# A change to a kernel

A Trainium2 kernel in raw Bass. Each change is traced through the code before it is run; then its result is given, and at the end why.

## The inputs

From the reference program:

~~~python
kernel_name = 'mk_conv_attn_hybrid_d2_conv_nchw256_r4_bcb2ce'
~~~

The reference program's inputs, by name, type and shape:

~~~text
x: float32 [16, 64, 16, 16]
L0_conv_w0: float32 [64, 64, 1, 1]
L0_conv_b0: float32 [64]
L0_conv_w1: float32 [128, 16, 3, 3]
L0_conv_b1: float32 [128]
L0_conv_w2: float32 [64, 32, 1, 1]
L0_conv_b2: float32 [64]
L0_conv_w3: float32 [128, 32, 1, 1]
L0_conv_b3: float32 [128]
L0_conv_weight: float32 [64, 64]
L1_attn_fc_w: float32 [64, 64]
L1_attn_fc_b: float32 [64]
L1_attn_score_w: float32 [64]
L1_ffn_Wr: float32 [64, 8]
L1_ffn_br: float32 [8]
L1_ffn_W1: float32 [8, 64, 64]
L1_ffn_b1: float32 [8, 64]
L1_ffn_g1: float32 [8, 64]
L1_ffn_be1: float32 [8, 64]
L1_ffn_m1: float32 [8, 64]
L1_ffn_v1: float32 [8, 64]
L1_ffn_W2: float32 [8, 64, 64]
L1_ffn_b2: float32 [8, 64]
L1_ffn_g2: float32 [8, 64]
L1_ffn_be2: float32 [8, 64]
L1_ffn_m2: float32 [8, 64]
L1_ffn_v2: float32 [8, 64]
L1_ffn_Wo: float32 [8, 64, 64]
L1_ffn_bo: float32 [8, 64]
~~~

## The kernel

This version passes the check below. Parts that the changes do not touch are left out, as marked.

~~~python
from contextlib import ExitStack
import concourse.bass as bass
from concourse import mybir
ALU = mybir.AluOpType
ACT = mybir.ActivationFunctionType
F32 = mybir.dt.float32
F32R = mybir.dt.float32r
AX_X, AX_XY = mybir.AxisListType.X, mybir.AxisListType.XY
P = 128
B, C, S = 16, 64, 16
PIX = S * S
HALF_PIX = PIX // 2
PAIRS = B // 2
NK = 2
PK = PAIRS // NK
# ... lines 16 to 20 left out
E, HID = 8, 64
EP = E // 2
Q = 2
STRIP = 32
NQ = 4
STRIPS = NQ
PQ = PAIRS // NQ
BQ = B // NQ
# ... lines 29 to 31 left out
COLS = dict(
    gn1=P, w0=P, b0=1, gn2=P, b1=2, ident=P, gn3=P, gna=C, w2=2 * C, b2=1, w3=4 * P, weight=2 * C,
    fc=P, fcb=1, score=2, wr=E, br=Q * E, ffn1=EP * P, ffn2=EP * P, ffo=EP * C,
    bn=5 * 3 * EP, swap=2 * P, ident2=C, centre=P,
)
ROW_COLS = dict(sel=Q * EP * P, bo=Q * P)
def columns(cols=COLS):
    at, out = 0, {}
    for name, n in cols.items():
        out[name] = (at, at + n)
# ... lines 42 to 60 stand in the diff
    row_where, n_rows = columns(ROW_COLS)
    n_early = where["b1"][1]
    x_pairs = x.rearrange("(b h) c y x -> b (h c) (y x)", h=2)
    out_pairs = out.rearrange("(b h) c y x -> b (h c) (y x)", h=2)
    with ExitStack() as ctx:
        def sb(name, shape, dt=F32):
            return ctx.enter_context(nc.sbuf_tensor(name, shape, dt))
# ... lines 68 to 70 left out
        def w(name, rows=P):
            a, b = where[name]
            return par[0:rows, a:b]
        row_par = sb("row_par", [STRIPS * STRIP, n_rows])
        def r_(name, strip=0):
            a, b = row_where[name]
            return row_par[strip * STRIP:(strip + 1) * STRIP, a:b]
        xin = sb("xin", [P, PAIRS, PIX])
        xnorm = sb("xnorm", [P, PAIRS, PIX])
        act0 = sb("act0", [P, PAIRS, PIX])
        norm0 = sb("norm0", [P, PAIRS, PIX])
        pad = sb("pad", [P, PAIRS, PAD, PAD])
        y = sb("y", [P, B, PIX])
        x1 = sb("x1", [P, PAIRS, PIX])
# ... lines 85 to 90 stand in the diff
        def by_quarter(t):
            return t[:].rearrange("p (k i) n -> p k (i n)", k=NQ)
        hch = by_quarter(xnorm)
        qch = by_quarter(act0)
        xn2 = hn
# ... lines 96 to 110 left out
        wb = sb("wb", [P, Q, EP, P])
        minus_half = sb("minus_half", [P, 32])
        warm = sb("warm", [P, 512], mybir.dt.bfloat16)
# ... lines 114 to 124 left out
                return t.rearrange("p (a b c) -> p a b c", a=dims[0], b=dims[1])
            return t
        bank = [ctx.enter_context(nc.psum_tensor(f"bank{i}", [P, 512], F32)) for i in range(8)]
# ... lines 128 to 139 stand in the diff
            "early_params_loaded", "params_loaded", "conv1_w_loaded", "rows_loaded", "out_stored")
        x_loaded = [sem(f"x_loaded_{n}") for n in range(PAIRS // 2)]
        vector_done = sem("vector_done")
# ... lines 143 to 145 left out
        rstd_ready = sem("rstd_ready")
        stats_ready = sem("stats_ready")
        pads_zeroed, consts_ready, warm_ready, ones_ready = sem_list("pads_zeroed", "consts_ready", "warm_ready", "ones_ready")
        spread1_ready = sem("spread1_ready")
        scales_folded = sem("scales_folded")
        xnorm_ready, conv0_done, act0_ready = sem_list("xnorm_ready", "conv0_done", "act0_ready")
        pad_ready, conv1_done, y_ready = sem_list("pad_ready", "conv1_done", "y_ready")
        window_tanh_ready = sem("window_tanh_ready")
        y_squared = sem("y_squared")
        gn3_shift_ready, y_normalised, gated_y_ready = sem_list("gn3_shift_ready", "y_normalised", "gated_y_ready")
        outconv_done, gn4_shift_ready, x_scaled, x1_ready = sem_list("outconv_done", "gn4_shift_ready", "x_scaled", "x1_ready")
# ... lines 157 to 163 stand in the diff
        xs_ready = sem("xs_ready")
        logits_ready, wexp_ready, wt_ready = sem_list("logits_ready", "wexp_ready", "wt_ready")
        spread_done, wb_ready = sem_list("spread_done", "wb_ready")
        z1_done, h1_ready, h1_by_dve, z2_done = sem_list("z1_done", "h1_ready", "h1_by_dve", "z2_done")
        h2_ready = sem("h2_ready")
        weighed = sem("weighed")
        mlp_done, res_ready = sem_list("mlp_done", "res_ready")
        def positions(names, without=()):
            found = [s for s in ORDER if s[0] in names and s not in without]
            return {s: i + 1 for i, s in enumerate(found)}
        SMALL_AT = positions({"gn1", "gn2", "s1row", "s2row", "gn3", "w2", "gna", "w3", "gn4", "score", "logits", "wt", "wb"}, {("wb", 1)})
        given = positions({"gn1", "gn2", "gn3", "win", "gna", "wan", "gn4"})
# ... lines 176 to 182 stand in the diff
                at += 1
                VAR_AT[part, k] = at
                var_tiles[part, k] = (f"{part}v{k}", rows, cols)
        def rstd(name):
            n, rows, cols = var_tiles[name]
            return tile(n + "r", rows, cols)
        def pairs_of(k):
            return slice(k * PQ, (k + 1) * PQ)
        def by_pixel_half(t, k):
            return t[:, pairs_of(k), :].rearrange("p i (q n) -> p q i n", q=Q)
        def flat(bank_):
            return bank_[:].rearrange("p (q i n) -> p q i n", q=Q, i=PQ)
        def image(k, i):
            return bank[CHAIN[k]][:, i * PIX:(i + 1) * PIX]
        def tokens(k):
            return bank[CHAIN[k]][:].rearrange("p (b c) -> p b c", c=C)
        def merged(t, k):
            return t[:, k].rearrange("p q b c -> p (q b) c")
# ... lines 201 to 204 left out
        def context_at(k, q, t):
            return 2 * (k * BQ + t - 1) + q + 1
# ... lines 207 to 209 left out
        def _(sp):
            for n in range(PAIRS // 2):
                pairs = slice(2 * n, 2 * n + 2)
                sp.dma_start(xin[:, pairs, :], x_pairs[pairs].rearrange("b p n -> p b n")).then_inc(x_loaded[n], 16)
# ... lines 214 to 217 left out
            for k in range(NQ):
                sp.wait_ge(res_ready, k + 1)
                sp.dma_start(out_pairs[pairs_of(k)].rearrange("b p n -> p b n"), res[:, pairs_of(k), :]).then_inc(out_stored, 16)
            sp.wait_ge(out_stored, 16 * NQ)
        @block.gpsimd
        def _(pool):
            G = nc.gpsimd
            def power(name):
                n, rows, cols = var_tiles[name]
                pool.wait_ge(var_ready, VAR_AT[name])
                G.tensor_tensor(rstd(name), tile(n, rows, cols), minus_half[0:rows, 0:cols], ALU.pow).then_inc(rstd_ready, 1)
            G.memset(warm[:], 0.0).then_inc(warm_ready, 1)
            G.memset(minus_half[:], -0.5).then_inc(consts_ready, 1)
            G.memset(ones[:], 1.0).then_inc(ones_ready, 1)
            for k in range(NK):
                G.memset(pad[:, k * PK:(k + 1) * PK], 0.0).then_inc(pads_zeroed, 1)
            pool.wait_ge(consts_ready, 1)
            for name, k in ORDER:
# ... lines 236 to 241 left out
                elif name in ("ln1", "ln2"):
                    power((name, k))
        @block.scalar
        def _(act):
# ... lines 246 to 256 stand in the diff
                A.activation(y[:, 2 * u:2 * u + 2, :], bank[CONV1[k][2 * j + h]][:].rearrange("p (b n) -> p b n", b=2),
                             ACT.Silu, bias=w("b1")[:, j:j + 1]).then_inc(y_ready, 1)
            def square_sums(u):
# ... lines 260 to 264 left out
            def window_tanh(k):
                act.wait_ge(small_free, SMALL_AT["w2", k])
                A.activation(tile(f"wth{k}", C, BQ * WIN), tile(f"wh{k}", C, BQ * WIN), ACT.Tanh).then_inc(window_tanh_ready, 1)
            def normalise_y(k):
                act.wait_ge(gn3_shift_ready, k + 1)
                r, nb = rstd(("gn3", k)), tile(f"gn3v{k}nb", P, BQ)
                for b in range(BQ):
                    img = y[:, k * BQ + b, :]
                    A.activation(img, img, ACT.Identity, bias=nb[:, b:b + 1], scale=r[:, b:b + 1]).then_inc(y_normalised, 1)
            def scale_residual(k):
                act.wait_ge(gn4_shift_ready, k + 1)
                r, nb = rstd(("gn4", k)), tile(f"gn4v{k}nb", P, PQ)
                for i in range(PQ):
                    A.activation(x1[:, k * PQ + i, :], image(k, i), ACT.Identity, bias=nb[:, i:i + 1],
                                 scale=r[:, i:i + 1]).then_inc(x_scaled, 1)
            def radix_tanh(k):
                act.wait_ge(small_ready, SMALL_AT["w3", k])
                A.activation(tile(f"wt{k}", P, BQ * WIN), bank[SMALL][:, 0:BQ * WIN], ACT.Tanh, scale=0.5).then_inc(small_free, 1)
# ... lines 283 to 288 stand in the diff
            def fc_tanh(n):
                act.wait_ge(fc_done, n + 1)
                A.activation(qch[:, n, :], bank[CHAIN[n]][:], ACT.Tanh, bias=w("fcb")).then_inc(qch_ready, 1)
            def attention_exps(k):
                act.wait_ge(exps_in, k + 1)
# ... lines 294 to 300 stand in the diff
            def spread_first_scales():
                act.wait_ge(scales_folded, 1)
                for v in range(2):
                    for e in range(EP):
                        A.activation(spread1[:, v, e, :], w("ident"), ACT.Copy,
                                     scale=tile("bns", P, 3 * EP)[:, v * EP + e:v * EP + e + 1]).then_inc(spread1_ready, 1)
            def relu1(m):
# ... lines 308 to 311 left out
                for h in range(2):
                    if (m, h) not in ON_DVE:
                        col = h * EP + e
                        A.activation(h1[(2 * m + h) % 4][:], bank[Z1[h]][:], ACT.Relu,
                                     bias=tile("bnb", P, 3 * EP)[:, col:col + 1]).then_inc(h1_ready, 1)
            def relu2(m):
                act.wait_ge(z2_done, m + 1)
                col = 2 * EP + units[2 * m][1]
                for h in range(2):
                    A.activation(held[2 * m + h], bank[Z2[h]][:], ACT.Relu,
                                 bias=tile("bnb", P, 3 * EP)[:, col:col + 1]).then_inc(h2_ready, 1)
            def route():
                act.wait_ge(logits_ready, 1)
                A.activation(tile("wexp", P, Q * E), tile("lg", P, Q * E), ACT.Exp).then_inc(wexp_ready, 1)
            def weights_copy(q):
# ... lines 327 to 333 stand in the diff
            act.wait_ge(early_params_loaded, 16)
            for name, k in ORDER:
                if name in stages:
# ... lines 337 to 340 left out
        def _(dve):
# ... lines 342 to 347 left out
            def each(t, rows, n, width):
                return t.rearrange("p (b o) -> p b o", o=1).broadcast_to([rows, n, width])
            def group_finish(name, n, rows=P):
# ... lines 351 to 356 left out
                V.scalar_tensor_tensor(tile(t, rows, n), ms[:, 1, :], EPS, sq, ALU.add, ALU.subtract).then_inc(var_ready, 1)
            def group_shift(name, n, rows=P, signal=None, unit=1.0):
                t, _, _ = var_tiles[name]
                dve.wait_ge(rstd_ready, VAR_AT[name])
                ins = V.scalar_tensor_tensor(tile(t + "nb", rows, n), tile(t + "ms", rows, 2, n)[:, 0, :], -unit, rstd(name), ALU.mult, ALU.mult)
                if signal is None:
                    step(ins)
                else:
                    ins.then_inc(signal, 1)
                    dve.wait_ge(signal, name[1] + 1)
                return rstd(name), tile(t + "nb", rows, n)
            def channel_stats(name, source, n, arrived=None):
                t, _, _ = var_tiles[name]
                raw = tile(t + "raw", P, n, 6)
                for i in range(n):
                    if arrived is not None:
                        arrived(i)
                    ins = V.bn_stats(raw[:, i, :], source(i))
                step(ins)
                parts = raw.rearrange("p n (a t) -> p n a t", a=2)
                V.scalar_tensor_tensor(parts[:, :, :, 0], parts[:, :, :, 1], float(HALF_PIX), parts[:, :, :, 1],
                                       ALU.mult, ALU.mult).then_inc(stats_ready, 1)
            def moments_finish(name, n):
                t, _, _ = var_tiles[name]
                ms, sq = tile(t + "ms", P, 2, n), tile(t + "sq", P, n)
                sums = bank[SMALL][:, 0:6 * n].rearrange("p (n a t) -> p n a t", n=n, a=2)
                dve.wait_ge(small_ready, SMALL_AT[name])
                V.tensor_reduce(ms[:, 0, :], sums[:, :, :, 1], AX_X, ALU.add)
                V.tensor_reduce(ms[:, 1, :], sums[:, :, :, 0:3:2], AX_XY, ALU.add).then_inc(small_free, 1)
                dve.wait_ge(small_free, SMALL_AT[name])
                step(V.scalar_tensor_tensor(sq, ms[:, 0, :], float(HALF_PIX) ** 2, ms[:, 0, :], ALU.mult, ALU.mult))
# ... lines 388 to 408 stand in the diff
                dve.wait_ge(params_loaded, 16)
                bn = w("bn").rearrange("p (a e) -> p a e", a=5)
                V.tensor_scalar(tile("bnvv0", P, 3 * EP), bn[:, 4, :], BN_EPS, None, ALU.add).then_inc(var_ready, 1)
            def fold_weights():
                bn = w("bn").rearrange("p (a e) -> p a e", a=5)
# ... lines 414 to 421 left out
                V.tensor_tensor(bnb, bnb, bn[:, 2, :], ALU.add).then_inc(scales_folded, 1)
                V.tensor_scalar(b2half[:], w("b2", C), 0.5, None, ALU.mult)
                w3 = w("w3", C + 1).rearrange("p (a s m) -> p a s m", a=2, s=2)
# ... lines 425 to 432 left out
            def scale_first_layer():
                dve.wait_ge(small_ready, SMALL_AT["s1row", 0])
                V.tensor_tensor(f1s[:].rearrange("p e m -> p (e m)"), w("ffn1"), bank[SMALL][:], ALU.mult).then_inc(small_free, 1)
            def scale_second_layer():
                dve.wait_ge(small_ready, SMALL_AT["s2row", 0])
                V.tensor_tensor(f2s[:].rearrange("p v e m -> p (v e m)"), w("ffn2"), bank[SMALL][:], ALU.mult).then_inc(small_free, 1)
# ... lines 439 to 452 left out
            def window_in(k):
                r, nb = group_shift(("gn3", k), BQ, signal=gn3_shift_ready)
# ... lines 455 to 462 left out
            def window_norm_stats(k):
# ... lines 464 to 468 left out
                V.tensor_reduce(tile(f"wr{k}", C, 2 * BQ), wa.rearrange("p a (b n) -> p (a b) n", n=WIN), AX_X,
                                ALU.add).then_inc(stats_ready, 1)
            def window_normalise(k):
                r, nb = group_shift(("gna", k), BQ, C)
# ... lines 473 to 475 left out
                V.tensor_tensor(an, an, each(nb, C, BQ, WIN), ALU.add).then_inc(stats_ready, 1)
            def gate_y(k):
                g = tile(f"gate{k}", P, BQ * 2, S)
                dve.wait_ge(small_free, SMALL_AT["w3", k])
# ... lines 480 to 483 left out
                V.tensor_tensor(yk, yk, g.rearrange("p n (o x) -> p n o x", o=1).broadcast_to([P, BQ * 2, 8, S]),
                                ALU.mult).then_inc(gated_y_ready, 1)
            def gn4_stats(k):
                channel_stats(("gn4", k), lambda i: image(k, i), PQ, lambda i: dve.wait_ge(outconv_done, k + 1))
            def residual1(k):
                group_shift(("gn4", k), PQ, signal=gn4_shift_ready, unit=HALF_PIX)
                for i in range(PQ):
                    dve.wait_ge(x_scaled, PQ * k + i + 1)
                    V.tensor_tensor(x1[:, k * PQ + i, :], x1[:, k * PQ + i, :], xin[:, k * PQ + i, :], ALU.add).then_inc(x1_ready, 1)
            def layer_norm_stats(name, n):
                dve.wait_ge(square_ready if name == "ln1" else square2_ready, n + 1)
                sq = tile(f"{name}sq{n}", P, Q * BQ)
                step(V.tensor_reduce(sq, merged(square, n), AX_X, ALU.add))
# ... lines 497 to 503 stand in the diff
                e = bank[SMALL][:, 0:Q * BQ].rearrange("p (q b) -> p q b", q=Q)
                for q in range(Q):
                    ins = V.tensor_tensor_scan(runmax[:, q, t0 + 1:t1 + 1], tile("lowest", P, BQ), e[:, q], runmax[:, q, t0:t0 + 1], ALU.max, ALU.max)
# ... lines 507 to 523 left out
            def scan_context(k):
                a_ = tile(f"coefa{k}", P, Q, BQ)
                for t in range(BQ):
                    if k == t == 0:
                        continue
                    for q in range(Q):
                        before = ctxs[:, k, q, t - 1] if t else ctxs[:, k - 1, q, BQ - 1]
                        if context_at(k, q, t - 1) > 0:
# ... lines 532 to 542 stand in the diff
                if k == 0:
                    V.tensor_tensor(total, xs[:, k, :, 0, :], xs[:, k, :, 1, :], ALU.add).then_inc(xsum_ready, 1)
                else:
                    dve.wait_ge(xsum_ready, k)
                    V.tensor_tensor(part, xs[:, k, :, 0, :], tile(f"xsum{k - 1}", P, Q, P), ALU.add).then_inc(pairs_added, 1)
                    dve.wait_ge(pairs_added, k)
                    V.tensor_tensor(total, part, xs[:, k, :, 1, :], ALU.add).then_inc(xsum_ready, 1)
            def relu1(m):
                if (m, 1) in ON_DVE:
# ... lines 552 to 555 left out
                    V.tensor_scalar(h1[(2 * m + 1) % 4][:], bank[Z1[1]][:], tile("bnb", P, 3 * EP)[:, col:col + 1], 0.0,
                                    ALU.add, ALU.max).then_inc(h1_by_dve, 1)
            def routing_weights():
                dve.wait_ge(small_ready, SMALL_AT["logits", 0])
                lg, mx = tile("lg", P, Q, E), tile("lmax", P, Q)
                V.scalar_tensor_tensor(lg, bank[SMALL][:, 0:Q * E].rearrange("p (q e) -> p q e", q=Q), 1.0 / B,
                                       w("br").rearrange("p (q e) -> p q e", q=Q), ALU.mult, ALU.add).then_inc(small_free, 1)
                dve.wait_ge(small_free, SMALL_AT["logits", 0])
                step(V.tensor_reduce(mx, lg, AX_X, ALU.max))
                V.tensor_tensor(lg, lg, each(mx, P, Q, E), ALU.subtract).then_inc(logits_ready, 1)
# ... lines 566 to 570 left out
                for s in range(STRIPS):
                    V.tensor_tensor(soft[:, s * STRIP:s * STRIP + Q * E].rearrange("p (q e) -> p q e", q=Q), ex,
                                    each(sm, P, Q, E), ALU.mult).then_inc(wt_ready, 1)
            def weights_turned():
                dve.wait_ge(small_ready, SMALL_AT["wt", 0])
                V.tensor_copy(tile("wT", P, P), bank[SMALL][:, 0:P]).then_inc(small_free, 1)
            def weigh(n):
                e = units[n][1]
                dve.wait_ge(wb_ready, Q)
                dve.wait_ge(h2_ready, n + 1)
                t = held[n].rearrange("p (q i n) -> p q i n", q=Q, i=PQ)
# ... lines 582 to 592 stand in the diff
                "w2": window_half, "gna": window_norm_stats, "gnaf": lambda k: group_finish(("gna", k), BQ, C),
                "wan": window_normalise, "gate": gate_y, "gn4": gn4_stats, "gn4f": lambda k: moments_finish(("gn4", k), PQ),
                "x1": residual1, "ln1": lambda n: layer_norm_stats("ln1", n), "hn": lambda k: layer_norm_scale("ln1", k, hn_ready),
# ... lines 596 to 602 stand in the diff
                    stages[name](k)
        @block.tensor
        def _(pe):
            T = nc.tensor
            def small(name):
                if SMALL_AT[name] > 1:
                    pe.wait_ge(small_free, SMALL_AT[name] - 1)
            def group_product(name, matrix, rhs, rows, n):
# ... lines 611 to 617 stand in the diff
                    T.matmul(bank[TURN][:], warm[:, 0:P], warm[:], start=True, stop=True)
            def keep_warm(n):
                if n == 0:
                    pe.wait_ge(y_ready, 8)
# ... lines 622 to 631 stand in the diff
                pe.wait_ge(spread1_ready, 2 * EP)
                for v in range(2):
                    ins = T.matmul(bank[SMALL][v * C:(v + 1) * C, :], ones[:], spread1[:, v].rearrange("p e m -> p (e m)"),
# ... lines 635 to 644 left out
            def conv1(n):
                k, tap = n // TAPS, n % TAPS
                if tap == 0:
                    if k == 0:
                        pe.wait_ge(conv1_w_loaded, 16)
                        pe.wait_ge(act0_ready, 2)
                    pe.wait_ge(pad_ready, PK * (k + 1))
                dy, dx = tap // 3, tap % 3
                for j in range(2):
                    b = k * PK + 2 * j
                    for h in range(2):
                        if tap == 0 and k and (j or h):
                            pe.wait_ge(y_ready, 2 * j + h)
                        for half in range(2):
                            rows, at = slice(C * h + 32 * half, C * h + 32 * half + 32), C * ((half + j) % 2)
# ... lines 660 to 663 left out
            def out_product(k):
                pe.wait_ge(gated_y_ready, k + 1)
                if k == 0:
                    pe.wait_ge(act0_ready, 4)
# ... lines 668 to 674 left out
            def block_of(k, q, i):
                at = (q * PQ + i) * P
                return bank[CHAIN[k]][:, at:at + P]
            def x1_block(k, q, i):
                return x1[:, k * PQ + i, q * P:(q + 1) * P]
            def to_tokens(k):
                pe.wait_ge(x_scaled, PQ * (k + 1))
                for i in range(PQ):
                    pe.wait_ge(x1_ready, PQ * k + i + 1)
                    for q in range(Q):
                        ins = T.matmul(block_of(k, q, i), x1_block(k, q, i), w("centre"), start=True, stop=True)
                ins.then_inc(tok_in_psum, 1)
            def pair_of(t, k, q, i):
# ... lines 688 to 693 stand in the diff
                ins.then_inc(hch_in_psum, 1)
            def fc(k):
                pe.wait_ge(hch_ready, k + 1)
                T.matmul(bank[CHAIN[k]][:], w("fc"), hch[:, k, :], start=True, stop=True).then_inc(fc_done, 1)
            def score(k):
                small(("score", k))
                pe.wait_ge(qch_ready, k + 1)
                for q in range(Q):
                    for i in range(PQ):
                        at, of = q * BQ + 2 * i, (q * PQ + i) * P
# ... lines 704 to 736 stand in the diff
                for q in range(Q):
                    ins = T.matmul(bank[SMALL][:, q * E:(q + 1) * E], tile(f"xsum{NQ - 1}", P, Q, P)[:, q, :], w("wr"), start=True, stop=True)
                ins.then_inc(small_ready, 1)
            def weights_transposed():
                small(("wt", 0))
                pe.wait_ge(wt_ready, STRIPS)
# ... lines 743 to 749 stand in the diff
                        at = (q * EP + e) * P
                        turned = tile("wT", P, P)[q * STRIP:(q + 1) * STRIP]
                        ins = T.matmul(bank[WEIGHTS[q]][:, e * P:(e + 1) * P], r_("sel", q)[:, at:at + P], turned, start=True, stop=True)
# ... lines 753 to 760 left out
            def layer1(m):
# ... lines 762 to 768 left out
                pe.wait_ge(xs_ready, k + 1)
                for h in range(2):
                    own = slice(h * C, (h + 1) * C)
                    for j in range(2):
                        to = slice(j * C, (j + 1) * C)
                        ins = T.matmul(bank[Z1[h]][to, :], f1s[own, e, to], xs[own, k], start=True, stop=True)
                ins.then_inc(z1_done, 1)
            def layer2(m):
                e = units[2 * m][1]
                if m == 0:
                    pe.wait_ge(ctx_added, 1)
                else:
                    pe.wait_ge(h2_ready, 2 * m)
                for h in range(2):
                    wait_relu1(m, h)
                    for half in range(2):
                        rows, at = slice(half * C, (half + 1) * C), C * ((half + h) % 2)
                        ins = T.matmul(bank[Z2[h]][at:at + C, :], f2s[rows, h, e, :], h1[(2 * m + h) % 4][rows, :], start=True, stop=True)
                ins.then_inc(z2_done, 1)
            def layer3(m):
                k, e, h = units[m]
# ... lines 790 to 800 stand in the diff
                "xnorm": conv0, "gn2": lambda k: moments_product(("gn2", k), w("gn2")),
                "s1row": lambda k: first_scale_rows(), "s2row": lambda k: second_scale_rows(),
                "conv": conv1,
                "gn3": lambda k: group_product(("gn3", k), w("gn3"), tile(f"wsum{k}", P, 2 * BQ), P, 2 * BQ),
# ... lines 805 to 812 stand in the diff
            pe.wait_ge(warm_ready, 1)
            for name, k in ORDER:
                if (name, k) == ("gn1", 0):
# ... lines 816 to 818 left out
def lay_out(inp):
# ... lines 820 to 858 left out
    w2 = np.zeros((C, C), f)
# ... lines 860 to 864 left out
    w3 = np.zeros((C + 1, 2, 2, C), f)
# ... lines 866 to 869 left out
        w3[C, 0, r, c] = inp["L0_conv_b3"][o]
# ... lines 871 to 887 left out
    bn = [[pair_rows(inp[f"L1_ffn_{n}{i}"], v).reshape(EP, P) for n in names] for i, v in ((1, 0), (1, 1), (2, 0))]
# ... lines 889 to 895 left out
    bo = twice(np.concatenate([inp["L1_ffn_bo"]] * 2, axis=1))
# ... lines 897 to 913 left out
~~~

## The check

Each version is built for the chip and then run in the instruction-level simulator with its race detector on. The run must end, and the outputs must be finite and agree with the reference within bounds. A version can fail by a data race, a semaphore race, a deadlock, NaN or inf, wrong values, a read of memory that it has not written, or a refusal by the build. The simulator fills memory that was never written with NaN and refuses most reads of bytes that still belong to an earlier tile.

## Change 1, to the kernel above

~~~diff
--- before.py
+++ after.py
@@ -42,19 +42,20 @@
         at += n
     return out, at
 ORDER = [(s.split(".")[0], int(s.split(".")[1])) for s in """
-    warm.0 warm.1 warm.2 warm.3 silu0.0 silu0.1 warm.4 warm.5 gn1.0 warm.6 warm.7 spr.0 warm.8 gn1f.0 warm.9 warm.10 silu.0 gn1.1 xnorm.0
-    gn1f.1 warm.11 warm.12 warm.13 warm.14 gn2.0 silu.1 gn2f.0 warm.15 xnorm.1 conv.0 conv.1 norm0.0 conv.2 conv.3 bn.0 gn2.1 silu.2 bnf.0
-    gn2f.1 conv.4 conv.5 conv.6 norm0.1 ws.0 conv.7 conv.8 ws.1 s2row.0 ws.2 conv.9 conv.10 gn3.0 conv.11 conv.12 silu.3 gn3f.0 conv.13
-    ws.3 win.0 w2.0 ynorm.0 conv.14 gna.0 gn3.1 gnaf.0 conv.15 conv.16 w3.0 conv.17 gn3f.1 silu.4 wan.0 silu.5 win.1 gate.0 w2.1 silu.6
-    outp.0 ws.4 gna.1 ws.5 ynorm.1 gnaf.1 gn3.2 gn4.0 silu.7 gn3f.2 w3.1 gn4f.0 wan.1 win.2 x1.0 w2.2 gate.1 tok.0 gna.2 ws.6 outp.1
-    gnaf.2 ws.7 ln1.0 ynorm.2 heat.0 gn4.1 wan.2 w3.2 gn4f.1 gn3.3 hn.0 heat.1 x1.1 hch.0 gn3f.3 gate.2 tok.1 win.3 ln1.1 fc.0 w2.3 outp.2
-    gna.3 score.0 gn4.2 gnaf.3 hn.1 ynorm.3 coef.0 cen.0 w3.3 wan.3 gn4f.2 att.0 scan.0 x1.2 hch.1 gate.3 ln2.0 tok.2 ln1.2 fc.1 s1row.0
-    outp.3 cen.1 gn4.3 xn2.0 gn4f.3 hn.2 t2.0 xt.0 x1.3 score.1 hch.2 coef.1 l1.0 tok.3 d1.0 fc.2 att.1 scan.1 d1.1 ln1.3 xr.0 l1.1 l2.0
-    ln2.1 score.2 l1.2 coef.2 l2.1 cen.2 hn.3 hch.3 d1.2 att.2 xn2.1 l2.2 l1.3 scan.2 fc.3 xt.1 d1.3 xr.1 ln2.2 score.3 coef.3 l1.4 l2.3
-    cen.3 d1.4 att.3 scan.3 l1.5 l2.4 d1.5 xn2.2 ln2.3 d1.6 l1.6 l2.5 xn2.3 xt.2 l1.7 l2.6 xt.3 d1.7 xr.2 l1.8 l2.7 l1.9 d1.8 xr.3 d1.9
-    logits.0 l2.8 l1.10 t2.1 wt.0 l2.9 wb.0 wb.1 l1.11 l2.10 t2.2 t2.3 l1.12 l2.11 mix.0 mix.1 l1.13 l2.12 mix.2 mix.3 l1.14 l2.13 mix.4
-    mix.5 l1.15 l2.14 mix.6 mix.7 mix.8 mix.9 l2.15 mix.10 mix.11 mix.12 mix.13 mix.14 mix.15 mix.16 mix.17 mix.18 mix.19 mix.20 mix.21
-    mix.22 mix.23 finish.0 mix.24 mix.25 finish.1 mix.26 mix.27 mix.28 mix.29 mix.30 finish.2 mix.31 finish.3
+    warm.0 warm.1 warm.2 warm.3 silu0.0 silu0.1 silu0.2 silu0.3 warm.4 warm.5 gn1.0 gn1.1 warm.6 warm.7 spr.0 warm.8 gn1f.0 gn1f.1 warm.9
+    warm.10 silu.0 gn1.2 gn1.3 xnorm.0 xnorm.1 gn1f.2 gn1f.3 warm.11 warm.12 warm.13 warm.14 gn2.0 gn2.1 silu.1 gn2f.0 gn2f.1 warm.15
+    xnorm.2 xnorm.3 conv.0 conv.1 norm0.0 norm0.1 conv.2 conv.3 bn.0 gn2.2 gn2.3 silu.2 bnf.0 gn2f.2 gn2f.3 conv.4 conv.5 conv.6 norm0.2
+    norm0.3 ws.0 conv.7 conv.8 ws.1 s2row.0 ws.2 conv.9 conv.10 gn3.0 conv.11 conv.12 silu.3 gn3f.0 conv.13 ws.3 win.0 w2.0 ynorm.0
+    conv.14 gna.0 gn3.1 gnaf.0 conv.15 conv.16 w3.0 conv.17 gn3f.1 silu.4 wan.0 silu.5 win.1 gate.0 w2.1 silu.6 outp.0 ws.4 gna.1 ws.5
+    ynorm.1 gnaf.1 gn3.2 gn4.0 silu.7 gn3f.2 w3.1 gn4f.0 wan.1 win.2 x1.0 w2.2 gate.1 tok.0 gna.2 ws.6 outp.1 gnaf.2 ws.7 ln1.0 xc.0
+    ynorm.2 heat.0 gn4.1 wan.2 w3.2 gn4f.1 gn3.3 hn.0 heat.1 x1.1 hch.0 gn3f.3 gate.2 tok.1 win.3 ln1.1 xc.1 fc.0 w2.3 outp.2 gna.3
+    score.0 gn4.2 gnaf.3 hn.1 ynorm.3 coef.0 w3.3 wan.3 gn4f.2 att.0 scan.0 cen.0 x1.2 hch.1 gate.3 ln2.0 tok.2 ln1.2 xc.2 fc.1 s1row.0
+    outp.3 gn4.3 xn2.0 gn4f.3 hn.2 t2.0 xt.0 x1.3 score.1 hch.2 coef.1 l1.0 tok.3 d1.0 fc.2 att.1 scan.1 cen.1 d1.1 ln1.3 xc.3 xr.0 l1.1
+    l2.0 ln2.1 score.2 l1.2 coef.2 l2.1 hn.3 hch.3 d1.2 att.2 xn2.1 l2.2 l1.3 scan.2 cen.2 fc.3 xt.1 d1.3 xr.1 ln2.2 score.3 coef.3 l1.4
+    l2.3 d1.4 att.3 scan.3 cen.3 l1.5 l2.4 d1.5 xn2.2 ln2.3 d1.6 l1.6 l2.5 xn2.3 xt.2 l1.7 l2.6 xt.3 d1.7 xr.2 l1.8 l2.7 l1.9 d1.8 xr.3
+    d1.9 logits.0 l2.8 l1.10 t2.1 wt.0 l2.9 wb.0 wb.1 t2.3 l1.11 l2.10 t2.2 l1.12 l2.11 mix.0 mix.1 l1.13 l2.12 mix.2 mix.3 l1.14 l2.13
+    mix.4 mix.5 l1.15 l2.14 mix.6 mix.7 mix.8 mix.9 l2.15 mix.10 mix.11 mix.12 mix.13 mix.14 mix.15 mix.16 mix.17 mix.18 mix.19 mix.20
+    mix.21 mix.22 mix.23 finish.0 mix.24 mix.25 finish.1 mix.26 mix.27 mix.28 mix.29 mix.30 finish.2 mix.31 finish.3
 """.split()]
 def conv_attention_experts(nc: bass.Bass, x: bass.AP, params: bass.AP, row_params: bass.AP, conv1_w: bass.AP, out: bass.AP):
     where, n_params = columns()
@@ -85,6 +86,7 @@
         more = sb("more", [P, 8, 512])
         square = sb("square", [P, NQ, Q, BQ, C])
         hn = sb("hn", [P, NQ, Q, BQ, C])
+        xc = sb("xc", [P, NQ, Q, BQ, C])
         ctxs = sb("ctxs", [P, NQ, Q, BQ, C])
         xs = sb("xs", [P, NQ, Q, PQ, P])
         h1 = [sb(f"h1_{i}", [P, 512]) for i in range(4)]
@@ -128,12 +130,12 @@
         CONV0 = ((0, 1), (5, 6))
         CONV1 = ((2, 3, 0, 1), (7, 2, 3, 0))
         CHAIN = (5, 1, 7, 0)
-        CONTEXT = (6, 1, 7, 0)
+        CONTEXT = 6
         SMALL = 4
         TURN = 7
         Z1, Z2 = (2, 3), (5, 6)
-        WEIGHTS = (4, 1)
-        OUT = (0, 1, 4, 7)
+        WEIGHTS = (4, 0)
+        OUT = (4, 1, 7, 0)
         def sem_list(*names):
             return [sem(n) for n in names]
         (early_params_loaded, params_loaded, conv1_w_loaded, rows_loaded, out_stored) = sem_list(
@@ -157,7 +159,7 @@
         tok_in_psum, square_ready, hn_ready, ctx_ready = sem_list("tok_in_psum", "square_ready", "hn_ready", "ctx_ready")
         hch_in_psum, hch_ready, fc_done, qch_ready = sem_list("hch_in_psum", "hch_ready", "fc_done", "qch_ready")
         exps_in, exps_ready = sem_list("exps_in", "exps_ready")
-        centred2, square2_ready, xn2_ready = sem_list("centred2", "square2_ready", "xn2_ready")
+        centred_kept, centred2, square2_ready, xn2_ready = sem_list("centred_kept", "centred2", "square2_ready", "xn2_ready")
         ctx_turned, ctx_added = sem_list("ctx_turned", "ctx_added")
         xt_ready = sem("xt_ready")
         pairs_added, xsum_ready = sem_list("pairs_added", "xsum_ready")
@@ -176,7 +178,7 @@
         STATS_AT = {({"win": "w2", "wan": "w3"}.get(name, name), k): n for (name, k), n in given.items()}
         var_tiles, VAR_AT, at = {}, {}, 0
         for name, k in ORDER:
-            parts = {"gn1f": [("gn1", P, PK)], "gn2f": [("gn2", P, PK)], "gn3f": [("gn3", P, BQ)], "gnaf": [("gna", C, BQ)],
+            parts = {"gn1f": [("gn1", P, PQ)], "gn2f": [("gn2", P, PQ)], "gn3f": [("gn3", P, BQ)], "gnaf": [("gna", C, BQ)],
                      "gn4f": [("gn4", P, PQ)], "bn": [("bnv", P, 3 * EP)],
                      "ln1": [("ln1", P, Q * BQ)], "ln2": [("ln2", P, Q * BQ)]}.get(name, [])
             for part, rows, cols in parts:
@@ -246,11 +248,9 @@
             A = nc.scalar
             act.dma_start(par[:, 0:n_early], params[:, 0:n_early]).then_inc(early_params_loaded, 16)
             def silu0(k):
-                for j in range(2):
-                    act.wait_ge(conv0_done, 2 * k + j + 1)
-                    b = k * PK + 2 * j
-                    A.activation(act0[:, b:b + 2, :], bank[CONV0[k][j]][:].rearrange("p (b n) -> p b n", b=2),
-                                 ACT.Silu, bias=w("b0")).then_inc(act0_ready, 1)
+                act.wait_ge(conv0_done, k + 1)
+                A.activation(act0[:, pairs_of(k), :], bank[CONV0[k // 2][k % 2]][:].rearrange("p (b n) -> p b n", b=2),
+                             ACT.Silu, bias=w("b0")).then_inc(act0_ready, 1)
             def silu1(u):
                 act.wait_ge(conv1_done, u + 1)
                 k, j, h = u // 4, (u // 2) % 2, u % 2
@@ -283,6 +283,9 @@
             def squares(n):
                 act.wait_ge(tok_in_psum, n + 1)
                 A.activation(merged(square, n), tokens(n), ACT.Square).then_inc(square_ready, 1)
+            def keep_centred(k):
+                act.wait_ge(tok_in_psum, k + 1)
+                A.activation(merged(xc, k), tokens(k), ACT.Copy).then_inc(centred_kept, 1)
             def hch_copies(n):
                 act.wait_ge(hch_in_psum, n + 1)
                 A.activation(hch[:, n, :], bank[CHAIN[n]][:], ACT.Copy).then_inc(hch_ready, 1)
@@ -294,7 +297,7 @@
                 A.activation(tile(f"aexp{k}", P, 2 * Q * BQ), tile(f"aarg{k}", P, 2 * Q * BQ), ACT.Exp).then_inc(exps_ready, 1)
             def squares2(n):
                 act.wait_ge(centred2, n + 1)
-                A.activation(merged(square, n), tokens(n), ACT.Square).then_inc(square2_ready, 1)
+                A.activation(merged(square, n), merged(xc, n), ACT.Square).then_inc(square2_ready, 1)
             def x_copies(n):
                 act.wait_ge(xt_ready, n + 1)
                 A.activation(xs[:, n], flat(bank[CHAIN[n]]), ACT.Copy).then_inc(xs_ready, 1)
@@ -327,7 +330,7 @@
                 act.wait_ge(spread_done, 1)
                 A.activation(wb[:, q], bank[WEIGHTS[q]][:].rearrange("p (e n) -> p e n", e=EP), ACT.Copy).then_inc(wb_ready, 1)
             stages = {"silu0": silu0, "silu": silu1, "ws": square_sums, "w2": window_tanh, "ynorm": normalise_y,
-                      "x1": scale_residual, "w3": radix_tanh, "ln1": squares, "hch": hch_copies, "fc": fc_tanh, "coef": attention_exps, "ln2": squares2,
+                      "x1": scale_residual, "w3": radix_tanh, "ln1": squares, "xc": keep_centred, "hch": hch_copies, "fc": fc_tanh, "coef": attention_exps, "ln2": squares2,
                       "xt": x_copies, "spr": lambda k: spread_first_scales(), "l1": relu1, "l2": relu2, "wb": weights_copy}
             act.wait_ge(consts_ready, 1)
             A.activation(tile("unused", P, 1), minus_half[:, 0:1], ACT.Silu)
@@ -388,21 +391,19 @@
                 V.scalar_tensor_tensor(tile(t, P, n), ms[:, 1, :], EPS, sq, ALU.add, ALU.subtract).then_inc(var_ready, 1)
             runmax, runsum = tile("runmax", P, Q, B + 1), tile("runsum", P, Q, B + 1)
             def gn1_stats(k):
-                channel_stats(("gn1", k), lambda i: xin[:, k * PK + i, :], PK,
-                              lambda i: dve.wait_ge(x_loaded[(k * PK + i) // 2], 16))
+                channel_stats(("gn1", k), lambda i: xin[:, k * PQ + i, :], PQ, lambda i: dve.wait_ge(x_loaded[k], 16))
             def normalise_x(k):
-                r, nb = group_shift(("gn1", k), PK, unit=HALF_PIX)
-                for i in range(PK):
-                    V.tensor_scalar(xnorm[:, k * PK + i, :], xin[:, k * PK + i, :], r[:, i:i + 1], nb[:, i:i + 1],
+                r, nb = group_shift(("gn1", k), PQ, unit=HALF_PIX)
+                for i in range(PQ):
+                    V.tensor_scalar(xnorm[:, k * PQ + i, :], xin[:, k * PQ + i, :], r[:, i:i + 1], nb[:, i:i + 1],
                                     ALU.mult, ALU.add).then_inc(xnorm_ready, 1)
             def gn2_stats(k):
-                channel_stats(("gn2", k), lambda i: act0[:, k * PK + i, :], PK,
-                              lambda i: dve.wait_ge(act0_ready, 2 * k + i // 2 + 1))
+                channel_stats(("gn2", k), lambda i: act0[:, k * PQ + i, :], PQ, lambda i: dve.wait_ge(act0_ready, k + 1))
             def normalise_0(k):
-                r, nb = group_shift(("gn2", k), PK, unit=HALF_PIX)
-                dve.wait_ge(pads_zeroed, k + 1)
-                for i in range(PK):
-                    b = k * PK + i
+                r, nb = group_shift(("gn2", k), PQ, unit=HALF_PIX)
+                dve.wait_ge(pads_zeroed, k // 2 + 1)
+                for i in range(PQ):
+                    b = k * PQ + i
                     V.tensor_scalar(pad[:, b, 1:S + 1, 1:S + 1], act0[:, b, :].rearrange("p (y x) -> p y x", y=S),
                                     r[:, i:i + 1], nb[:, i:i + 1], ALU.mult, ALU.add).then_inc(pad_ready, 1)
             def batch_norm_variances():
@@ -497,7 +498,8 @@
                 V.tensor_scalar(tile(var_tiles[name, n][0], P, Q * BQ), sq, 1.0 / C, EPS, ALU.mult, ALU.add).then_inc(var_ready, 1)
             def layer_norm_scale(name, n, ready):
                 dve.wait_ge(rstd_ready, VAR_AT[name, n])
-                V.tensor_tensor(merged(hn, n), tokens(n), each(rstd((name, n)), P, Q * BQ, C), ALU.mult).then_inc(ready, 1)
+                dve.wait_ge(centred_kept, n + 1)
+                V.tensor_tensor(merged(hn, n), merged(xc, n), each(rstd((name, n)), P, Q * BQ, C), ALU.mult).then_inc(ready, 1)
             def attention_coefficients(k):
                 t0, t1 = k * BQ, (k + 1) * BQ
                 dve.wait_ge(small_ready, SMALL_AT["score", k])
@@ -532,11 +534,14 @@
                             dve.wait_ge(ctx_ready, context_at(k, q, t - 1))
                         V.scalar_tensor_tensor(ctxs[:, k, q, t], before, a_[:, q, t:t + 1], ctxs[:, k, q, t],
                                                ALU.mult, ALU.add).then_inc(ctx_ready, 1)
+            def add_to_centred(k):
+                dve.wait_ge(centred_kept, k + 1)
+                dve.wait_ge(ctx_ready, context_at(k, Q - 1, BQ - 1))
+                V.tensor_tensor(merged(xc, k), merged(xc, k), merged(ctxs, k), ALU.add).then_inc(centred2, 1)
             def add_context(k):
-                dve.wait_ge(ctx_turned, k + 1)
-                dve.wait_ge(centred2, k + 1)
+                dve.wait_ge(ctx_turned, 1)
                 t = by_pixel_half(x1, k)
-                V.tensor_tensor(t, t, flat(bank[CONTEXT[k]]), ALU.add).then_inc(ctx_added, 1)
+                V.tensor_tensor(t, t, flat(bank[CONTEXT]), ALU.add).then_inc(ctx_added, 1)
             def sum_pairs(k):
                 dve.wait_ge(xs_ready, k + 1)
                 total, part = tile(f"xsum{k}", P, Q, P), tile(f"xpart{k}", P, Q, P)
@@ -582,11 +587,12 @@
                 V.tensor_tensor(t, t, wb[:, :, e:e + 1, :].broadcast_to([P, Q, PQ, P]), ALU.mult).then_inc(weighed, 1)
             def finish(k):
                 dve.wait_ge(mlp_done, PER_OUT * (k + 1))
-                dve.wait_ge(ctx_added, k + 1)
+                if k == 0:
+                    dve.wait_ge(ctx_added, 1)
                 V.tensor_tensor(by_pixel_half(res, k), flat(bank[OUT[k]]), by_pixel_half(x1, k), ALU.add).then_inc(res_ready, 1)
             stages = {
-                "gn1": gn1_stats, "gn1f": lambda k: moments_finish(("gn1", k), PK), "xnorm": normalise_x,
-                "gn2": gn2_stats, "gn2f": lambda k: moments_finish(("gn2", k), PK), "norm0": normalise_0,
+                "gn1": gn1_stats, "gn1f": lambda k: moments_finish(("gn1", k), PQ), "xnorm": normalise_x,
+                "gn2": gn2_stats, "gn2f": lambda k: moments_finish(("gn2", k), PQ), "norm0": normalise_0,
                 "bn": lambda k: batch_norm_variances(), "bnf": lambda k: fold_weights(),
                 "s1row": lambda k: scale_first_layer(), "s2row": lambda k: scale_second_layer(),
                 "ws": window_stats, "gn3": gn3_stats, "gn3f": lambda k: group_finish(("gn3", k), BQ), "win": window_in,
@@ -596,7 +602,7 @@
                 "coef": attention_coefficients, "att": attend, "scan": scan_context, "ln2": lambda n: layer_norm_stats("ln2", n),
                 "xn2": lambda k: layer_norm_scale("ln2", k, xn2_ready),
                 "logits": lambda k: routing_weights(), "mix": weigh, "finish": finish,
-                "wt": lambda k: weights_turned(), "xr": sum_pairs, "t2": add_context, "d1": relu1,
+                "wt": lambda k: weights_turned(), "xr": sum_pairs, "t2": lambda k: add_context(k) if k == 0 else None, "cen": add_to_centred, "d1": relu1,
             }
             for name, k in ORDER:
                 if name in stages:
@@ -611,7 +617,7 @@
                 small(name)
                 pe.wait_ge(stats_ready, STATS_AT[name])
                 T.matmul(bank[SMALL][0:rows, 0:n], matrix, rhs, start=True, stop=True).then_inc(small_ready, 1)
-            def moments_product(name, matrix, n=PK):
+            def moments_product(name, matrix, n=PQ):
                 group_product(name, matrix, tile(var_tiles[name][0] + "raw", P, 6 * n), P, 6 * n)
             def warm_up(n):
                 for _ in range(WARM):
@@ -622,10 +628,8 @@
                 for _ in range(WARM):
                     T.matmul(bank[Z1[0]][:], warm[:, 0:P], warm[:], start=True, stop=True)
             def conv0(k):
-                for j in range(PK // 2):
-                    b = k * PK + 2 * j
-                    pe.wait_ge(xnorm_ready, b + 2)
-                    T.matmul(bank[CONV0[k][j]][:], w("w0"), xnorm[:, b:b + 2, :], start=True, stop=True).then_inc(conv0_done, 1)
+                pe.wait_ge(xnorm_ready, PQ * (k + 1))
+                T.matmul(bank[CONV0[k // 2][k % 2]][:], w("w0"), xnorm[:, pairs_of(k), :], start=True, stop=True).then_inc(conv0_done, 1)
             def first_scale_rows():
                 small(("s1row", 0))
                 pe.wait_ge(ones_ready, 1)
@@ -688,6 +692,7 @@
                 return t[:, k, q, 2 * i:2 * i + 2, :].rearrange("p b c -> p (b c)")
             def to_channels(k):
                 pe.wait_ge(hn_ready, k + 1)
+                pe.wait_ge(centred_kept, k + 1)
                 for q in range(Q):
                     for i in range(PQ):
                         ins = T.transpose(block_of(k, q, i), pair_of(hn, k, q, i), w("ident"))
@@ -704,33 +709,28 @@
                         ins = T.matmul(bank[SMALL][:, at:at + 2], qch[:, k, of:of + P], w("score"), start=True, stop=True)
                 ins.then_inc(small_ready, 1)
             def x_transposes(k):
+                pe.wait_ge(qch_ready, k + 1)
                 pe.wait_ge(xn2_ready, k + 1)
                 for q in range(Q):
                     for i in range(PQ):
                         ins = T.transpose(block_of(k, q, i), pair_of(xn2, k, q, i), w("ident"))
                 ins.then_inc(xt_ready, 1)
-            def centre_again(k):
-                pe.wait_ge(qch_ready, k + 1)
-                for q in range(Q):
-                    for i in range(PQ):
-                        T.matmul(block_of(k, q, i), x1_block(k, q, i), w("centre"), start=(q == i == 0), stop=False)
-            def add_context(k):
-                for i in range(PQ):
-                    for q in range(Q):
-                        pe.wait_ge(ctx_ready, context_at(k, q, 2 * i + 1))
-                        ins = T.matmul(block_of(k, q, i), w("ident"), pair_of(ctxs, k, q, i), start=False, stop=(i == PQ - 1 and q == Q - 1))
-                ins.then_inc(centred2, 1)
             def context_out(k):
                 if k == 0:
                     pe.wait_ge(act0_ready, 4)
                 else:
                     pe.wait_ge(xs_ready, k + 1)
+                if k == NQ - 1:
+                    pe.wait_ge(wb_ready, Q)
+                to = bank[CONTEXT if k == 0 else OUT[k]]
                 for i in range(PQ):
                     for q in range(Q):
                         at = (q * PQ + i) * P
                         pe.wait_ge(ctx_ready, context_at(k, q, 2 * i + 1))
-                        ins = T.transpose(bank[CONTEXT[k]][:, at:at + P], pair_of(ctxs, k, q, i), w("ident"))
-                ins.then_inc(ctx_turned, 1)
+                        ins = T.matmul(to[:, at:at + P], pair_of(ctxs, k, q, i), w("ident"), is_transpose=True,
+                                       start=(q == i == 0), stop=(k == 0 and q == Q - 1 and i == PQ - 1))
+                if k == 0:
+                    ins.then_inc(ctx_turned, 1)
             def logits():
                 small(("logits", 0))
                 pe.wait_ge(xsum_ready, NQ)
@@ -743,7 +743,7 @@
                 T.transpose(bank[SMALL][:, 0:P], tile("wsoft", P, P), w("ident")).then_inc(small_ready, 1)
             def weights_spread():
                 small(("wb", 0))
-                pe.wait_ge(ctx_added, 2)
+                pe.wait_ge(xs_ready, NQ)
                 pe.wait_ge(rows_loaded, 16 * STRIPS)
                 for e in range(EP):
                     for q in range(Q):
@@ -790,11 +790,10 @@
                 pe.wait_ge(weighed, m + 1)
                 if m == 0:
                     pe.wait_ge(wb_ready, Q)
-                    pe.wait_ge(ctx_added, NQ)
                     for q in range(Q):
                         for s in range(STRIPS):
                             turned = tile("wT", P, P)[s * STRIP:(s + 1) * STRIP].rearrange("p (o n) -> p o n", o=1).broadcast_to([STRIP, PQ, P])
-                            T.matmul(bank[OUT[s]][:, q * PIX:(q + 1) * PIX], r_("bo", s)[:, q * P:(q + 1) * P], turned, start=(q == 0), stop=False)
+                            T.matmul(bank[OUT[s]][:, q * PIX:(q + 1) * PIX], r_("bo", s)[:, q * P:(q + 1) * P], turned, start=(q == s == 0), stop=False)
                 T.matmul(bank[OUT[k]][h * C:(h + 1) * C, :], wo[:, e, :], held[m], start=False, stop=(e == EP - 1)).then_inc(mlp_done, 1)
             stages = {
                 "warm": warm_up, "heat": keep_warm, "gn1": lambda k: moments_product(("gn1", k), w("gn1")),
@@ -805,8 +804,8 @@
                 "w2": lambda k: group_product(("w2", k), w("w2")[:, k % 2 * C:(k % 2 + 1) * C], tile(f"win{k}", P, BQ * WIN), C, BQ * WIN),
                 "gna": lambda k: group_product(("gna", k), w("gna", C), tile(f"wr{k}", C, 2 * BQ), C, 2 * BQ),
                 "w3": lambda k: group_product(("w3", k), w3d[:, k % 2, :], tile(f"wan{k}", C + 1, BQ * WIN), P, BQ * WIN),
-                "outp": out_product, "gn4": lambda k: moments_product(("gn4", k), w("gn1"), PQ),
-                "tok": to_tokens, "hch": to_channels, "fc": fc, "score": score, "xt": x_transposes, "cen": centre_again, "ln2": add_context, "t2": context_out,
+                "outp": out_product, "gn4": lambda k: moments_product(("gn4", k), w("gn1")),
+                "tok": to_tokens, "hch": to_channels, "fc": fc, "score": score, "xt": x_transposes, "t2": context_out,
                 "logits": lambda k: logits(), "mix": layer3, "wt": lambda k: weights_transposed(), "wb": lambda q: weights_spread() if q == 0 else None,
                 "l1": layer1, "l2": layer2,
             }
~~~

### Trace

1. Hunks, in order.
- ORDER: gn1, gn1f, xnorm, silu0, gn2, gn2f, norm0 get four trips; `xc.k` is added; `cen.k` moves behind `scan.k`; `t2.3` moves behind `wb.1`.
- New SBUF tensor `xc`.
- Banks: `CONTEXT = 6`, `WEIGHTS = (4, 0)`, `OUT = (4, 1, 7, 0)`.
- New semaphore `centred_kept`.
- `var_tiles` for gn1/gn2: width PQ = 2.
- `silu0`: one activation per trip.
- `keep_centred`: ScalarE copies `tokens(k)` (bank CHAIN[k]) into `xc`.
- `squares2` reads `xc`; stage "xc" is registered.
- VectorE gn1/gn2 stages work per quarter.
- `layer_norm_scale` reads `xc`, waits `centred_kept`.
- `add_to_centred`: `xc += ctxs`, raises `centred2`; `add_context` runs for k = 0 only.
- `finish` waits `ctx_added` for k = 0 only.
- `moments_product` default PQ; `conv0` one matmul per trip.
- `to_channels` waits `centred_kept`; `x_transposes` waits `qch_ready`.
- `centre_again` and TensorE `add_context` removed; `context_out` writes OUT[k] for k ≥ 1.
- `weights_spread` waits `xs_ready >= NQ`.
- `layer3` drops `ctx_added >= NQ`; `start` only at q = s = 0.

2. SBUF growth. `xc` is 4·2·4·64·4 = 8192 bytes per partition. The total cannot be formed because several allocations are left out.

3. Front-end counts. `x_loaded[k]` covers pairs 2k..2k+1 = `k*PQ+i`. `conv0(k)` waits `xnorm_ready` 2, 4, 6, 8 and writes banks 0, 1, 5, 6. `silu0(k)` waits `conv0_done >= k+1`, and `gn2_stats(k)` waits `act0_ready >= k+1`. `pads_zeroed` needs 1, 1, 2, 2 for pairs 0-1, 2-3, 4-5, 6-7, matching PK = 4 per memset. `conv1` still waits `pad_ready` 4 and 8, `act0_ready` 2. These totals are unchanged.

4. Bank SMALL in the front end. SMALL_AT: gn1.0..3 = 1..4, gn2.0..3 = 5..8. `group_product` begins with `small(name)`: `pe.wait_ge(small_free, SMALL_AT[name] - 1)`. So the matmul for gn1.1 needs `small_free >= 1`, which `moments_finish(("gn1", 0))` raises. VectorE order: gn1.0, gn1.1, gn1f.0, gn1f.1, gn1.2, gn1.3, xnorm.0, xnorm.1, gn1f.2, gn1f.3. TensorE order: gn1.0, gn1.1, gn1.2, gn1.3, xnorm.0, xnorm.1. The matmul gn1.0 needs stats 1; gn1f.0 then frees; gn1.1 runs; gn1f.1 frees (2); gn1.2 needs stats 3 and free 2, both given. Those need `rstd_ready` 1 and 2 from GpSimd, not TensorE. No cycle here.

5. gn2 against conv1. TensorE order: xnorm.0, xnorm.1, gn2.0, gn2.1, xnorm.2, xnorm.3, conv.0..3, gn2.2, gn2.3, conv.4. VectorE order: gn1f.3, gn2.0, gn2.1, gn2f.0, gn2f.1, xnorm.2, xnorm.3, norm0.0, norm0.1, bn.0, gn2.2, gn2.3, bnf.0, gn2f.2, gn2f.3. gn2.0 on TensorE needs free 4 (gn1f.3) and `act0_ready` 1 through the stats; ScalarE starts with silu0.0..3. gn2.1 needs free 5 from gn2f.0. conv.0 needs `pad_ready` 4 from norm0.1. gn2.2 on VectorE needs `act0_ready` 3, from conv0(2), issued earlier. Each wait is met by something earlier. The GpSimd lines calling `power` for gn1f/gn2f are left out.

6. Removed waits. `centre_again` carried `qch_ready >= k+1`; `x_transposes` now carries it before overwriting bank CHAIN[k]. `to_channels` overwrites that bank after `hn_ready` and `centred_kept`; `squares(k)` precedes `hn.k` through `square_ready`, `var_ready`, `rstd_ready`. The bank's readers are finished.

7. `xc`. `keep_centred(k)` writes it after `tok_in_psum`. `hn.k` reads after `centred_kept`. `cen.k` waits `centred_kept` and `ctx_ready >= context_at(k, 1, 3)` = 8, 16, 24, 32 by `2*(4k+2)+2` = 6, 14, 22, 30; the formula gives the latter. `scan_context` raises 6 for k = 0 (t = 0 skipped) and 8 per later quarter: 6, 14, 22, 30. It matches. Does the write in `cen.k` follow the read in `hn.k`? `hn_ready` leads through hch, fc, score, coef to VectorE's `small_ready` wait, so yes. `squares2` waits `centred2`; `xn2.k` follows through `square2_ready`. `xn2 = hn`, rewritten after the same chain.

8. Bank 6. t2.0 writes it after `act0_ready >= 4`; VectorE `add_context(0)` reads after `ctx_turned`; `layer2(0)` waits `ctx_added >= 1` before Z2 = (5, 6). `finish(0)` waits the same count, reached once.

9. Banks 1 and 7 (t2.1, t2.2). Each waits `xs_ready >= k+1`, so `x_copies(k)` has read CHAIN[k] = OUT[k]. Bank 1 was WEIGHTS[1] before and is no longer. Later writers are the `layer3` matmuls only.

10. Bank 0. `weights_spread` waits `xs_ready >= 4`, covering `x_copies(3)`. Could that wait close a cycle? ScalarE has xt.2, l1.7, l2.6, xt.3 before wb.0, and TensorE issues xt.3 well before wb.0, so it is met. Both `weights_copy` trips wait `spread_done >= 1`; t2.3 waits `wb_ready >= 2`. ScalarE order is l2.9, wb.0, wb.1, l1.11; TensorE order is l2.9, wb.0, t2.3, l1.11. Nothing ScalarE needs before wb.1 comes after t2.3.

11. Bank 4 as OUT[0]. `small(("wb", 0))` waits for `weights_turned` to free it; `layer3` at m = 0 waits `wb_ready >= 2`, then s = 0, q = 0 has `start=True`. The bits of the whole bank clear on all four quadrants, q = 1 overwrites columns 256-511, and the experts accumulate.

12. Accumulation onto the turned context. t2.k sets `start` at q = i = 0 only; blocks go to columns 0, 256, 128, 384. The first clears the bank's bits, the other three find clear bits and overwrite. Do the bias matmuls with `start=False` then add? The Trainium skill, "PSUM — Partial Sum Buffer", states that a matmul without the first flag adds where the bit is set, that an fp32 transpose did set the bit on its outputs, and that only 1- or 2-byte transposes clear the bank regardless. `ctxs` and the banks are F32, so all 512 columns carry set bits, and bias and expert products add. Layout `(q*PQ+i)*P` equals `flat`, and `q*PIX` spans PQ·P = 256 columns. `finish(k)` adds `x1` without context for k ≥ 1, so context counts once.

13. Values of the second norm. Before: centred x1 plus `ctxs` in PSUM. After: the same sum in `xc`. Equal up to rounding.

14. Row tiles. The "bo" matmuls use strip s into four different banks 4, 1, 7, 0. `weights_spread` uses strips 0, 1 into banks 4, 0. Bank 0: strip 1 writes, then the wait on `wb_ready`, then t2.3. Bank 0 bias write (strip 3) follows full-height t2.3, with l1.11 to l2.11 and their waits between. Bank 4: strip 0 in both uses. No two of these row tiles share a bank at once.

15. New operands. `keep_centred` is a ScalarE PSUM read into SBUF; `add_to_centred` has two SBUF inputs from partition 0. The definition of `T.matmul` with `is_transpose=True` and `stop=False` is not printed; no printed line refuses it.

16. Weighing. No cycle, unordered access or count mismatch appears in the printed lines. The riskiest new access is t2.3 overwriting bank 0 while ScalarE copies WEIGHTS[1]; `pe.wait_ge(wb_ready, Q)` closes it. Remaining doubt lies in the accumulation onto transposed data, in the builder's acceptance of the open transpose group, and in SBUF room. The version is expected to pass.

Verdict before the run: it passes the check (chance of passing: 66 in 100).

### Result

The version passed the check.

## Why change 1 passed

A near version failed with a data race:

~~~text
PsumBankConflict: PSUM bank conflict (core 0): DVE READ(bank5) and the earlier Activation READ(bank5) both use PSUM bank 5, partitions 0-31, and nothing orders them: the earlier instruction is Activation instruction #55 and engine DVE is only synchronized with Activation instructions through #54.
Prior Instruction I-218 : ACT Activation wait:S[tok_in_psum]>=1 out=[dt.float32@xc_set:[[2048, 128], [1, 512]]] in=[dt.float32@bank5_set:[[512, 128], [1, 512]], 0, 1, 0] func=ActivationFunctionType.Copy  update:S[centred_kept]++1
[cut]
~~~

From that version to this one (the hunks that bear on the fault; 8 others are left out):

~~~diff
--- before.py
+++ after.py
@@ -502,5 +499,6 @@
             def layer_norm_scale(name, n, ready):
                 dve.wait_ge(rstd_ready, VAR_AT[name, n])
-                V.tensor_tensor(merged(hn, n), tokens(n) if name == "ln1" else merged(xc, n), each(rstd((name, n)), P, Q * BQ, C), ALU.mult).then_inc(ready, 1)
+                dve.wait_ge(centred_kept, n + 1)
+                V.tensor_tensor(merged(hn, n), merged(xc, n), each(rstd((name, n)), P, Q * BQ, C), ALU.mult).then_inc(ready, 1)
             def attention_coefficients(k):
                 t0, t1 = k * BQ, (k + 1) * BQ
~~~

The exposed place is bank `CHAIN[k]` after `to_tokens`. The change gives it a second ScalarE reader, `keep_centred`, placed right behind `squares` (`ln1.0 xc.0`).

The rule comes from the message and from the Trainium skill, "PSUM — Partial Sum Buffer", which agree: two engines on one bank and quadrant collide, even when both only read.

In the near version `layer_norm_scale` still read `tokens(n)` for "ln1" after `rstd_ready` alone. That wait reaches back through `var_ready` and `square_ready` to `squares`, likely Activation #54. It does not cover the copy, I-218 (#55, updating `centred_kept`). The VectorE instruction is cut from the message; it is likely `hn.0`, since `CHAIN[0]` is 5.

The original kernel had the same `tokens(n)` read. There `squares` was the only ScalarE reader of the tokens before `hn.k` (`squares2` read `tokens(n)` again only after `centred2`), so the chain covered it.

This version reads `merged(xc, n)` from SBUF, which takes this VectorE read off the bank. `dve.wait_ge(centred_kept, n + 1)` orders it after the copy. Either the old read with that wait or the new read without it: not run.

The accumulation onto the turned context passed in the simulator; on the chip, not run.

The trace in hindsight. The forecast was right. Step 7 held the deciding line ("`hn.k` reads after `centred_kept`"), but only as a write-then-read order on `xc`. No step named the read-against-read bank conflict it avoids, and step 16 ranked t2.3 on bank 0 as riskiest.

Step 7 is false in "= 8, 16, 24, 32": `context_at(k, 1, 3)` is 8k + 6, so 6, 14, 22, 30, as the same step then corrects.

The result settles SBUF room (step 2), the build's acceptance of the open transpose group (step 15), and step 12's accumulation in the simulator only. Steps 2 and 5 rested on left-out lines, and step 15 on a definition that is not printed.

To carry over. When a change adds a reader of a PSUM bank on one engine, list that bank's readers on other engines and check that their waits reach the new instruction itself, not just the one before it. Two reads from different engines on one bank and quadrant need an order too.
